# A change to a kernel

A Trainium2 kernel in raw Bass. Each change is traced through the code before it is run; then its result is given, and at the end why.

## The inputs

From the reference program:

~~~python
kernel_name = 'mk_metaformer_d1_conv_nchw128_b10ce7'
~~~

The reference program's inputs, by name, type and shape:

~~~text
x: float32 [2, 128, 64, 64]
L0_conv_b1_offw: float32 [2, 128, 1, 1]
L0_conv_b1_offb: float32 [2]
L0_conv_b1_modw: float32 [1, 128, 1, 1]
L0_conv_b1_modb: float32 [1]
L0_conv_b1_regw: float32 [256, 128, 1, 1]
L0_conv_b1_gng: float32 [256]
L0_conv_b1_gnb: float32 [256]
L0_conv_b2_offw: float32 [2, 128, 1, 1]
L0_conv_b2_offb: float32 [2]
L0_conv_b2_modw: float32 [1, 128, 1, 1]
L0_conv_b2_modb: float32 [1]
L0_conv_b2_regw: float32 [256, 128, 1, 1]
L0_conv_b2_gng: float32 [256]
L0_conv_b2_gnb: float32 [256]
L0_conv_b3_offw: float32 [18, 128, 3, 3]
L0_conv_b3_offb: float32 [18]
L0_conv_b3_modw: float32 [9, 128, 3, 3]
L0_conv_b3_modb: float32 [9]
L0_conv_b3_regw: float32 [256, 128, 3, 3]
L0_conv_b3_gng: float32 [256]
L0_conv_b3_gnb: float32 [256]
L0_conv_b4_offw: float32 [98, 128, 7, 7]
L0_conv_b4_offb: float32 [98]
L0_conv_b4_modw: float32 [49, 128, 7, 7]
L0_conv_b4_modb: float32 [49]
L0_conv_b4_regw: float32 [256, 128, 7, 7]
L0_conv_b4_gng: float32 [256]
L0_conv_b4_gnb: float32 [256]
L0_conv_pool_w: float32 [256, 128, 1, 1]
L0_conv_pool_gng: float32 [256]
L0_conv_pool_gnb: float32 [256]
L0_conv_fuse_w: float32 [128, 1280, 1, 1]
L0_conv_fuse_gng: float32 [128]
L0_conv_fuse_gnb: float32 [128]
L0_ffn_sigma: float32 [16]
L0_ffn_phi: float32 [4096, 16]
L0_ffn_M_u: float32 [4, 3, 128, 128]
L0_ffn_M_phi_plus: float32 [4, 16, 128, 128]
L0_ffn_M_phi_minus: float32 [4, 16, 128, 128]
L0_ffn_log_weights: float32 [4]
L0_ffn_gumbel: float32 [4]
~~~

## The kernel

This version passes the check below. Parts that the changes do not touch are left out, as marked.

~~~python
import concourse.bass as bass
from concourse import mybir
from contextlib import ExitStack
B, C, H, W = 2, 128, 64, 64
HW = H * W
O = 256
TAPS = 49 + 9 + 1 + 1
BRANCHES = ((0, 49), (49, 1), (50, 1), (51, 9))
NBR = len(BRANCHES)
PAD = 3
HP = H + 2 * PAD
TS = H + 3
# ... lines 13 to 19 stand in the diff
HALF = HW // 2
SEG = 4
S = 16
NB = HALF // S
NF = NB
# ... lines 25 to 37 left out
class Steps:
    def __init__(self, eng, sem, base=0):
        self.eng, self.sem, self.base, self.n = eng, sem, base, 0
    def then(self, ins):
        self.n += 1
        ins.then_inc(self.sem, 1)
        self.eng.wait_ge(self.sem, self.base + self.n)
def flat(ap):
    n = len(ap.shape) - 1
    names = " ".join("abcdef"[:n])
    return ap.rearrange(f"p {names} -> p ({names})")
def stage_normalise(nc, x, tables, ident, eps6, xpart, xn, w_om, wom):
    ctx = ExitStack()
    with ctx:
        sb = lambda name, shape, dt=F32: ctx.enter_context(nc.sbuf_tensor(name, shape, dt))
        sem = lambda name: ctx.enter_context(nc.semaphore(name))
        BANKS = 4
        xg = [sb(f"xg{i}", [C, CH]) for i in range(GI)]
        xt = [sb(f"xt{i}", [128, 4, C]) for i in range(GI)]
        stats = sb("ln_stats", [128, GI, 4, 6])
        mv = sb("ln_mv", [128, GI, 4, 2])
        sd = sb("ln_sd", [128, GI, 4])
        rs = sb("ln_rs", [128, GI, 4])
        zero = sb("zero", [TS, 2 * 4 * C])
        xnpad = sb("xnpad", [C, HP, HP])
# ... lines 63 to 67 left out
        x_loaded = [sem(f"x_loaded{i}") for i in range(GI)]
# ... lines 69 to 73 left out
        xn_turned = sem("xn_turned")
        xn_copied = sem("xn_copied")
        summed = sem("x_summed")
        table_written = sem("table_written")
        wom_loaded = sem("wom_loaded")
        xn_stored = sem("xn_stored")
        grid = tables[0].rearrange("(y x) s -> y x s", x=TS)
        work = ExitStack()
        block = work.enter_context(nc.Block())
        def write_table(q, i, half):
            src = xt[i][64 * half:64 * half + 64, :, :]
            for slot, (dy, dx) in enumerate(((0, 0), (0, 1), (1, 0), (1, 1))):
                y0 = 8 * i + half + 2 - dy
                dst = grid[y0:y0 + 7:2, 2 - dx:2 - dx + W, slot * C:(slot + 1) * C]
                q.dma_start(dst.rearrange("t x c -> x t c"), src).then_inc(table_written, 16)
        @block.gpsimd
        def _(pool):
            pool.memset(zero[:], 0.0).then_inc(zero_set, 1)
            pool.memset(xnpad[:], 0.0).then_inc(pad_zeroed, 1)
        @block.sync
        def _(sp):
# ... lines 95 to 101 left out
            sp.dma_start(wom[:], w_om).then_inc(wom_loaded, 16)
            sp.wait_ge(border_written, 64)
            for i in range(GI):
                sp.wait_ge(xn_ready, i + 1)
                write_table(sp, i, 0)
                sp.wait_ge(xn_copied, i + 1)
                lo = 0 if i == 0 else 8 * i + PAD
                hi = HP if i == GI - 1 else 8 * i + PAD + 8
                sp.dma_start(xn[0][:, lo:hi, :], xnpad[:, lo:hi, :]).then_inc(xn_stored, 16)
            sp.wait_ge(table_written, 16 * 8 * GI)
            sp.wait_ge(xn_stored, 16 * GI)
            sp.wait_ge(wom_loaded, 16)
        @block.tensor
        def _(pe):
# ... lines 116 to 124 left out
            for i in range(GI):
                pe.wait_ge(xn_ready, i + 1)
                if i >= BANKS:
                    pe.wait_ge(xn_copied, i - BANKS + 1)
                for j in range(4):
                    last = nc.tensor.transpose(ps_n[i % BANKS][:, 128 * j:128 * j + 128], xt[i][:, j, :], ident[:, :])
                last.then_inc(xn_turned, 1)
# ... lines 132 to 134 left out
        def _(dve):
# ... lines 136 to 144 left out
            def total(i):
                dve.wait_ge(xn_copied, i + 1)
                nc.vector.tensor_reduce(xpart[:, 0, i:i + 1], xnpad[:, 8 * i + PAD:8 * i + PAD + 8, PAD:PAD + W],
                                        AX.XY, ALU.add).then_inc(summed, 1)
# ... lines 149 to 160 left out
            for i in range(GI - 2, GI):
                total(i)
            dve.wait_ge(summed, GI)
        @block.scalar
        def _(act):
            for i in range(GI):
                act.dma_start(xg[i][:, :], x[0, :, i * CH:i * CH + CH]).then_inc(x_loaded[i], 16)
            act.wait_ge(pad_zeroed, 1)
            act.wait_ge(border_written, 64)
            def root(i):
                act.wait_ge(var_ready, i + 1)
                nc.scalar.activation(sd[:, i, :], mv[:, i, :, 1], ACT.Sqrt, bias=eps6[:, 0:1]).then_inc(sd_ready, 1)
            root(0)
            for i in range(GI):
                if i + 1 < GI:
                    root(i + 1)
                act.wait_ge(xn_ready, i + 1)
                write_table(act, i, 1)
                act.wait_ge(xn_turned, i + 1)
                nc.scalar.activation(xnpad[:, 8 * i + PAD:8 * i + PAD + 8, PAD:PAD + W],
                                     ps_n[i % BANKS][:, :].rearrange("p (y x) -> p y x", x=W), ACT.Copy)\
                    .then_inc(xn_copied, 1)
        work.close()
        with nc.Block() as clearing:
            @clearing.sync
            def _(sp):
                for s in x_loaded + [zero_set, border_written, pad_zeroed, x_turned, var_ready, sd_ready,
                                     dve_step, xn_ready, xn_turned, xn_copied, summed, table_written, wom_loaded, xn_stored]:
                    sp.sem_clear(s)
def stage_branches(nc, x, xn, tables, wom, base_om, bias_om, row_off, regw, ident, eps6, om_dram, y_dram, ystats, xpart):
    ctx = ExitStack()
    with ctx:
        sb = lambda name, shape, dt=F32: ctx.enter_context(nc.sbuf_tensor(name, shape, dt))
        sem = lambda name: ctx.enter_context(nc.semaphore(name))
# ... lines 195 to 201 stand in the diff
        fl = sb("fl", [128, 2, TAPS])
        gt = sb("gt", [128, 2, TAPS])
        fr = sb("fr", [128, 2, TAPS])
        a = sb("a", [128, 2, TAPS])
        om_next = sb("om_next", [128, 5, TAPS])
# ... lines 207 to 212 stand in the diff
        yb = [sb(f"yb{h}", [128, 2, CH]) for h in range(3)]
        YB = (0, 1, 2, 1)
        xw = sb("xw", [128, CH])
        xnp = sb("xnp", [C, 8, HP])
        stats1 = sb("stats1", [128, 4, 6])
        mv1 = sb("mv1", [128, 4, 2])
        sd1 = sb("sd1", [128, 4])
        rs1 = sb("rs1", [128, 4])
# ... lines 221 to 231 stand in the diff
        sig_ready = sem("sig_ready")
        sig_used = sem("sig_used")
        step = sem("om_step")
# ... lines 235 to 241 stand in the diff
        paired = sem("paired")
        blended = sem("blended")
        turned = sem("turned")
# ... lines 245 to 257 left out
        xn_turned = sem("x1_xn_turned")
        xn_copied = sem("x1_xn_copied")
        xn_summed = sem("x1_xn_summed")
        xn_stored = sem("x1_xn_stored")
        table_written = sem("x1_table_written")
# ... lines 263 to 289 stand in the diff
            return om[0][:, m, c, :] if c < 2 else omw[0][:, 3 * m + c - 2, :]
        @block.sync
# ... lines 292 to 303 stand in the diff
                    .then_inc(spilled, 16)
            def load_om(g):
                sp.wait_ge(spilled, 16 * (4 * g + 4 - AHEAD))
                sp.wait_ge(blended, (g - 1) * TAPS + RING)
# ... lines 308 to 315 left out
            def load_x(c):
                sp.wait_ge(table_written, 16 * 8 * c)
                if c:
                    sp.wait_ge(xn_turned, c)
                sp.dma_start(xw[:, :], x[1, :, c * CH:c * CH + CH]).then_inc(x_loaded, 16)
            def write_table(c):
                sp.wait_ge(xn_ready, c + 1)
                for half in range(2):
                    for slot, (dy, dx) in enumerate(((0, 0), (0, 1), (1, 0), (1, 1))):
                        y0 = 8 * c + half + 2 - dy
                        dst = far[y0:y0 + 7:2, 2 - dx:2 - dx + W, slot * C:(slot + 1) * C]
                        sp.dma_start(dst.rearrange("t x c -> x t c"), xt1[64 * half:64 * half + 64, :, :])\
                            .then_inc(table_written, 16)
# ... lines 329 to 337 stand in the diff
                sp.dma_start(far[y:y + 2, :, :].rearrange("y x s -> (y x s)").rearrange("(p n) -> p n", p=TS),
                             zeros[0:TS, :]).then_inc(far_written, 16)
            for c in (0, TS - 2):
                sp.dma_start(far[2:TS - 2, c:c + 2, :].rearrange("y x s -> y (x s)"), zeros[0:TS - 4, :])\
                    .then_inc(far_written, 16)
# ... lines 343 to 365 stand in the diff
                    load_om(om_at[n])
                if k == 55:
                    for br in range(NBR - 1):
# ... lines 369 to 372 left out
                if c is not None:
                    load_x(c)
                if n == X_FIRST:
                    sp.wait_ge(far_written, 64)
                    sp.sem_inc(stored[2], 16)
                c = chunk_at(n, 5)
                if c is not None:
                    write_table(c)
                c = chunk_at(n, 8)
                if c is not None:
                    store_xn(c)
            for h in range(3):
                sp.wait_ge(stored[h], 16 + 16 * YB.count(h) * NG)
        @block.gpsimd
        def _(pool):
            pool.memset(yb[2][0:TS, :, :], 0.0).then_inc(border_zeroed, 1)
            pool.memset(xnp[:], 0.0).then_inc(pad_zeroed, 1)
            def gather(g, k, j):
                pool.indirect_dma_start(G[k % RING][:, j, :], None, tables[g // GI],
                                        bass.IndirectOffsetOnAxis(ap=om[g % 2][:, j, 0, k:k + 1].bitcast(I32), axis=0))\
# ... lines 393 to 397 left out
            for n in range(RING, NT):
                g, k = divmod(n, TAPS)
                if k == 0:
                    pool.wait_ge(om_loaded[g % 2], 32 * ((g + 1) // 2))
                    if g == GI:
                        pool.wait_ge(table_written, 16 * 8 * GI)
# ... lines 404 to 407 left out
        def _(act):
            act.dma_start(base[:], base_om).then_inc(params, 16)
            act.dma_start(P[:], bias_om.rearrange("(a k) t -> a k t", a=1).to_broadcast([128, 3, TAPS]))\
                .then_inc(params, 16)
            act.dma_start(rowt[:], row_off).then_inc(params, 16)
            act.sem_inc(evacuated, 2)
            def sigmoid(m):
                act.wait_ge(mod_ready, m + 1)
                act.wait_ge(sig_used, m + 1)
                nc.scalar.activation(sg[:, :], P[:, 2, :], ACT.Sigmoid).then_inc(sig_ready, 1)
            def corner0(n):
                g, k = divmod(n, TAPS)
                act.wait_ge(gathered[k % RING], (n // RING) * 64 + 64)
                for j in range(4):
                    last = nc.scalar.activation(G[k % RING][:, j, 0:C], G[k % RING][:, j, 0:C], ACT.Copy,
                                                scale=om[g % 2][:, j, 1, k:k + 1])
                last.then_inc(first_corner, 1)
            def copy_out(n):
# ... lines 426 to 428 left out
                nc.scalar.activation(sT[n % 2][:, :], ps_t[n % 2][:, :], ACT.Copy).then_inc(copied, 1)
            def evacuate(g, br):
                act.wait_ge(summed, g * TAPS + ends[br])
                n = YB.count(YB[br])
                act.wait_ge(stored[YB[br]], g * (16 * n) + 16 * (YB[:br].count(YB[br]) + 1))
                act.wait_ge(measured, g * NBR + (2 if br < NBR - 1 else br + 1))
# ... lines 435 to 440 stand in the diff
            def copy_x(c):
                act.wait_ge(xn_turned, c + 1)
                act.wait_ge(xn_stored, 16 * (2 + c))
                if c:
                    act.wait_ge(xn_summed, c)
                nc.scalar.activation(xnp[:, :, PAD:PAD + W], ps_s[:, :, :].rearrange("p j (y x) -> p (j y) x", x=W),
                                     ACT.Copy).then_inc(xn_copied, 1)
            for m in range(AHEAD):
                sigmoid(m)
            for n in range(NT + LAG + 1):
                g, k = divmod(n, TAPS)
                if n < NT:
                    corner0(n)
                if k - LAG in ends[:NBR - 1]:
                    evacuate(g, ends.index(k - LAG))
                if k == LAG and g:
# ... lines 457 to 465 stand in the diff
                c = chunk_at(n, 6)
                if c is not None:
                    copy_x(c)
        @block.vector
        def _(dve):
            dve.sem_inc(blended, RING)
            dve.sem_inc(measured, 2)
            dve.sem_inc(sig_used, 1)
            dve.wait_ge(params, 48)
            nc.vector.tensor_tensor(base[:], base[:], P[:], ALU.add).then_inc(base_ready, 1)
            dve.wait_ge(base_ready, 1)
            ROW_STEPS, WEIGHT_STEPS = 10, 4
            PER = ROW_STEPS + WEIGHT_STEPS
            row = a[:, 0, :]
# ... lines 480 to 486 stand in the diff
                st.then(nc.vector.tensor_scalar(P[:, 0:2, :], P[:, 0:2, :], 0.0, float(H + 2), ALU.max, ALU.min))
                st.then(nc.vector.tensor_copy(pi[:], P[:, 0:2, :]))
                st.then(nc.vector.tensor_copy(fl[:], pi[:]))
                st.then(nc.vector.tensor_tensor(gt[:], fl[:], P[:, 0:2, :], ALU.is_gt))
                st.then(nc.vector.tensor_tensor(fl[:], fl[:], gt[:], ALU.subtract))
                st.then(nc.vector.tensor_tensor(fr[:], P[:, 0:2, :], fl[:], ALU.subtract))
                st.then(nc.vector.scalar_tensor_tensor(row, fl[:, 0, :], float(TS), fl[:, 1, :], ALU.mult, ALU.add))
                if m > AHEAD:
                    dve.wait_ge(spilled, 16 * (m - AHEAD))
                st.then(nc.vector.tensor_copy(plane(m, 0).bitcast(I32), row))
                assert st.n == ROW_STEPS
            def weights(m):
                st = Steps(dve, step, m * PER + ROW_STEPS)
# ... lines 500 to 502 left out
                dve.sem_inc(sig_used, 1)
# ... lines 504 to 510 left out
                dve.sem_inc(offsets_ready, 1)
            def blend(n):
                g, k = divmod(n, TAPS)
                part = lambda lo, hi: G[k % RING][:, :, lo * C:hi * C].rearrange("p j (c d) -> p j c d", c=hi - lo)
                whole = lambda c: G[k % RING][:, :, c * C:(c + 1) * C]
                dve.wait_ge(gathered[k % RING], (n // RING) * 64 + 64)
                nc.vector.scalar_tensor_tensor(part(1, 4), part(1, 4), 1.0,
# ... lines 518 to 522 left out
                nc.vector.scalar_tensor_tensor(part(0, 2), part(2, 4), 1.0, part(0, 2), ALU.mult, ALU.add)\
# ... lines 524 to 526 left out
                nc.vector.scalar_tensor_tensor(acc[n % 3][:, :, :], whole(1), 1.0, whole(0), ALU.mult, ALU.add)\
# ... lines 528 to 533 left out
            ln = Steps(dve, ln_step)
# ... lines 535 to 549 left out
            def total_x(c):
                dve.wait_ge(xn_copied, c + 1)
                nc.vector.tensor_reduce(xpart[:, 1, c:c + 1], xnp[:, :, PAD:PAD + W], AX.XY, ALU.add)\
                    .then_inc(xn_summed, 1)
            for m in range(AHEAD):
                rows(m)
                weights(m)
            for n in range(NT + 5):
# ... lines 558 to 567 stand in the diff
                    for br in range(NBR - 1):
                        measure(g, br)
                if k == 4 and g:
                    measure(g - 1, NBR - 1)
                c = chunk_at(n, 1)
                if c is not None:
                    measure_x(c)
                c = chunk_at(n, 3)
                if c is not None:
                    normalise_x(c)
                c = chunk_at(n, 8)
                if c is not None:
                    total_x(c)
            dve.wait_ge(measured, NBR * NG + 2)
            dve.wait_ge(xn_summed, GI)
# ... lines 583 to 605 stand in the diff
                    pe.wait_ge(copied, n - 1)
                for j in range(4):
                    last = nc.tensor.transpose(ps_t[n % 2][:, 128 * j:128 * j + 128], acc[n % 3][:, j, :], ident[:, :])
                last.then_inc(turned, 1)
            def contract(n):
                g, k = divmod(n, TAPS)
# ... lines 612 to 616 left out
                for half in range(2):
                    last = nc.tensor.matmul(ps_y[:, half, :], R[:, k, 128 * half:128 * half + 128],
                                            sT[n % 2][:, :], start=(k == t0), stop=(k == ends[br] - 1))
                last.then_inc(summed, 1)
            def turn_x(c):
                pe.wait_ge(x_loaded, 16 * (c + 1))
                if c:
                    pe.wait_ge(xn_copied, c)
                for j in range(4):
                    last = nc.tensor.transpose(ps_s[:, j, :], xw[:, 128 * j:128 * j + 128], ident[:, :])
                last.then_inc(x_turned, 1)
            def turn_xn(c):
                pe.wait_ge(xn_ready, c + 1)
# ... lines 630 to 639 stand in the diff
                if n >= LAG and ended:
                    contract(n - LAG)
# ... lines 642 to 650 stand in the diff
                c = chunk_at(n, 5)
                if c is not None:
# ... lines 653 to 658 stand in the diff
    st.then(nc.vector.tensor_scalar(var, var, 0.0, None, ALU.max))
    dve.sem_inc(ready, 1)
    dve.wait_ge(act_sem, 1)
    st.then(nc.vector.reciprocal(sd, sd))
# ... lines 663 to 665 left out
def stage_fuse(nc, gate, y_dram, ystats, xpart, pool_w, fuse_w, gnp, gnf, blk16, blk8, eps5, fu, fa, fb):
    ctx = ExitStack()
    with ctx:
        sb = lambda name, shape, dt=F32: ctx.enter_context(nc.sbuf_tensor(name, shape, dt))
        sem = lambda name: ctx.enter_context(nc.semaphore(name))
# ... lines 671 to 688 left out
        yin = [sb(f"yin{h}", [128, 2 * NBR, CH]) for h in range(YR)]
        fstats = sb("fstats", [C, NG * 6])
# ... lines 691 to 696 left out
        ps_s = ctx.enter_context(nc.psum_tensor("ps_s", [128, 2, 64], F32))
        ps_f = [ctx.enter_context(nc.psum_tensor(f"ps_f{h}", [C, CH], F32)) for h in range(YR)]
        params = sem("f_params")
        step = sem("f_step")
# ... lines 701 to 719 left out
        block = ctx.enter_context(nc.Block())
        view = lambda t: t.rearrange("p (b n) -> p b n", b=B)
        @block.sync
        def _(sp):
            sp.dma_start(pw[:], pool_w).then_inc(params, 16)
            sp.dma_start(fw[:], fuse_w).then_inc(params, 16)
            sp.dma_start(gp[:], gnp).then_inc(params, 16)
            sp.dma_start(gf[:], gnf).then_inc(params, 16)
            with sp.Fori(0, NG // YR) as i:
                for h in range(YR):
                    sp.wait_ge(fused, i * YR + h + 1)
                    sp.dma_start(yin[h][:], y_dram[bass.ds(i * YR + h, 1), :, :, :, :]
                                 .rearrange("g b h p n -> (g p) (b h) n")).then_inc(y_loaded[h], 16)
        @block.tensor
        def _(pe):
            pe.sem_inc(fused, YR)
# ... lines 736 to 758 left out
            nc.tensor.matmul(ps_s[:, 0, 0:2 * B], blk8[:, :], flat(fme[:]), start=True, stop=True).then_inc(fgm_ready, 1)
        @block.scalar
        def _(act):
            act.sem_inc(fu_ready, YR)
# ... lines 763 to 766 left out
            act.sem_inc(gate, 1)
            with act.Fori(0, B) as b:
                with act.Fori(0, GI // YR) as i:
                    k = b * (GI // YR) + i
                    def copy_out(h):
                        act.wait_ge(fused, k * YR + h + 1 + YR)
                        act.sem_inc(gate, 1)
                        nc.scalar.activation(fu[:, bass.ds(b * HW + i * (YR * CH) + h * CH, CH)], ps_f[h][:, :],
                                             ACT.Identity, bias=bias5[:, bass.ds(b, 1)]).then_inc(fu_ready, 1)
                    for h in range(YR):
                        act.wait_ge(y_loaded[h], k * 16 + 16)
                        act.sem_inc(gate, 1)
# ... lines 779 to 789 left out
        def _(dve):
# ... lines 791 to 810 left out
            dve.sem_inc(ab_ready, 1)
# ... lines 812 to 817 left out
            with dve.Fori(0, NG // YR) as i:
                for h in range(YR):
                    dve.wait_ge(fu_ready, i * YR + h + 1 + YR)
                    dve.sem_inc(gate, 1)
                    nc.vector.bn_stats(fstats[:, bass.ds(i * (6 * YR) + h * 6, 6)],
                                       fu[:, bass.ds(i * (YR * CH) + h * CH, CH)]).then_inc(fu_measured, 1)
            dve.wait_ge(fu_measured, NG)
# ... lines 825 to 829 left out
            nc.vector.tensor_tensor(fme[:, 1, :], fme[:, 1, :], fmv[:, :, 1], ALU.add).then_inc(fme_ready, 1)
# ... lines 831 to 834 left out
def stage_sum(nc, gate, x, fu, fa, fb, accum):
    ctx = ExitStack()
    with ctx:
        sb = lambda name, shape, dt=F32: ctx.enter_context(nc.sbuf_tensor(name, shape, dt))
        sem = lambda name: ctx.enter_context(nc.semaphore(name))
        xg = [sb(f"t_xg{h}", [C, CH]) for h in range(2)]
        rb = [sb(f"t_rb{h}", [C, CH]) for h in range(2)]
        pair = lambda name: [sem(f"{name}{h}") for h in range(2)]
# ... lines 843 to 845 left out
        block = ctx.enter_context(nc.Block())
# ... lines 847 to 849 left out
        def _(sp):
            with sp.Fori(0, B) as b:
                with sp.Fori(0, NH) as i:
                    for h in range(2):
                        sp.wait_ge(t_added[h], b * NH + i + 1)
                        sp.dma_start(xg[h][:, :], x[bass.ds(b, 1), :, bass.ds(i * (2 * CH) + h * CH, CH)]
                                     .rearrange("b c n -> (b c) n")).then_inc(x_loaded[h], 16)
        @block.scalar
        def _(act):
            with act.Fori(0, B) as b:
                with act.Fori(0, NH) as i:
                    for h in range(2):
                        act.wait_ge(t_added[h], b * NH + i + 1)
                        act.sem_inc(gate, 1)
                        nc.scalar.activation(rb[h][:, :], fu[:, bass.ds(b * HW + i * (2 * CH) + h * CH, CH)], ACT.Relu,
                                             bias=fb[:, bass.ds(b, 1)], scale=fa[:, bass.ds(b, 1)])\
                            .then_inc(relu_ready[h], 1)
        @block.vector
        def _(dve):
            for h in range(2):
                dve.sem_inc(t_added[h], 1)
            with dve.Fori(0, B) as b:
                with dve.Fori(0, NH) as i:
                    for h in range(2):
                        k = b * NH + i
                        dve.wait_ge(x_loaded[h], k * 16 + 16)
                        dve.wait_ge(relu_ready[h], k + 1)
                        by_block = lambda t: t[:, :].rearrange("c (n s p) -> c p s n", s=S, p=2)
                        nc.vector.tensor_tensor(
                            accum[:, bass.ds(b * 2, 2), :, bass.ds(i * (2 * NC) + h * NC, NC)],
                            by_block(rb[h]), by_block(xg[h]), ALU.add).then_inc(t_added[h], 1)
def stage_tokens(nc, ident, eps5, accum, uT, dft, dft_edge, spec_dram):
    ctx = ExitStack()
    with ctx:
        sb = lambda name, shape, dt=F32: ctx.enter_context(nc.sbuf_tensor(name, shape, dt))
        sem = lambda name: ctx.enter_context(nc.semaphore(name))
# ... lines 886 to 892 left out
        hi = [sb(f"spec_hi{h}", [128, 2, CH], F32R) for h in range(2)]
        lo = [sb(f"spec_lo{h}", [128, 2, CH], F32R) for h in range(2)]
# ... lines 895 to 916 left out
        step = sem("t_step")
        block = ctx.enter_context(nc.Block())
# ... lines 919 to 926 left out
        def _(sp):
            sp.dma_start(fwd[:], dft.rearrange("n (h m) -> n h m", h=2)).then_inc(params, 16)
            sp.dma_start(fwd_edge[:], dft_edge.rearrange("n (h m) -> n h m", h=2)).then_inc(params, 16)
            for n, (b, p, q) in enumerate(chunks):
                sp.wait_ge(lo_ready, n + 1)
                for half in range(2):
                    for h, t, _ in PARTS:
                        sp.dma_start(bins(b, half, h, (S + 1) * p + 4 * q, 4),
                                     t[n % 2][:, half, :].bitcast(F32)).then_inc(spec_stored[n % 2], 16)
                if p == 1 and q == QS - 1:
                    sp.wait_ge(elo_ready, b + 1)
                    for half in range(2):
                        for h, _, t in PARTS:
                            sp.dma_start(bins(b, half, h, S, 1), t[:, b, half, :].bitcast(F32))\
                                .then_inc(edge_stored, 16)
            for h in range(2):
                sp.wait_ge(spec_stored[h], 6 * 16 * (NCH // 2))
            sp.wait_ge(edge_stored, 6 * 16 * B)
        @block.gpsimd
        def _(pool):
            pool.memset(uT[:, :, 0, 0:1], 0.0).then_inc(edge_zeroed, 1)
        @block.scalar
        def _(act):
# ... lines 950 to 952 left out
            def copy_out(n):
# ... lines 954 to 965 left out
                if p == 1 and q == QS - 1:
                    act.wait_ge(edge_done, b + 1)
                    nc.scalar.activation(ehi[:, b, :, :], ps_e[:, :, :], ACT.Copy).then_inc(ehi_ready, 1)
# ... lines 969 to 1052 left out
def stage_mixtures(nc, phi, dft_taps, m_phi, m_u, sigma, logw, gumbel, accum, uT, mh, ml, hot, kern_dram, t_dram):
    ctx = ExitStack()
    with ctx:
        sb = lambda name, shape, dt=F32: ctx.enter_context(nc.sbuf_tensor(name, shape, dt))
        sem = lambda name: ctx.enter_context(nc.semaphore(name))
# ... lines 1058 to 1074 left out
        pair = lambda name: [sem(f"{name}{h}") for h in range(2)]
        params = sem("s_params")
        phi_loaded = sem("phi_loaded")
        step = sem("s_step")
# ... lines 1079 to 1093 left out
        block = ctx.enter_context(nc.Block())
# ... lines 1095 to 1125 left out
        def _(act):
            act.wait_ge(params, 64)
            act.wait_ge(z_ready, 1)
            nc.scalar.activation(ys[:], lw[:], ACT.Exp, bias=sm[:, 1:2]).then_inc(e_ready, 1)
            nc.scalar.activation(sg[:], sg[:], ACT.Sqrt).then_inc(sig_rooted, 1)
            act.wait_ge(sig_rooted, 1)
            nc.scalar.activation(sg[:], sg[:], ACT.Sqrt).then_inc(sig_rooted, 1)
            for n, (q, c) in enumerate(kernels):
                act.wait_ge(k_done, n + 1)
                nc.scalar.activation(khi[:, q, c, :], ps_k[n % 2][:, :], ACT.Copy).then_inc(k_high, 1)
            act.wait_ge(sig_rooted, 2)
            for k in range(KF):
                c, n = divmod(k, KC)
                act.wait_ge(mt_ready, c + 1)
                nc.scalar.activation(mh[:, :, k, :], mt[c % 2][:, :, n, :], ACT.Copy, scale=sg[:, k:k + 1])\
                    .then_inc(m_rounded, 1)
        @block.vector
        def _(dve):
            dve.sem_inc(added, 2)
# ... lines 1145 to 1174 left out
            def add_regions(hi):
                nonlocal n
                while n < hi:
# ... lines 1178 to 1180 left out
                    nc.vector.tensor_tensor(acc, acc, ps_m[n % 2][:, :, :], ALU.add).then_inc(added, 1)
# ... lines 1182 to 1202 left out
        def _(pe):
# ... lines 1204 to 1210 left out
            for n, (b, p, q) in enumerate(regions):
                pe.wait_ge(added, n + 1)
                for lo, hi, seg in SEGMENTS:
                    for lag in range(3):
                        src, shift = (p - lag) % 2, (p - lag) // 2
# ... lines 1216 to 1220 left out
def stage_spectral(nc, gate, spec_dram, kern_dram, y2_dram, mh, ml, ident):
    ctx = ExitStack()
    with ctx:
        sb = lambda name, shape, dt=F32: ctx.enter_context(nc.sbuf_tensor(name, shape, dt))
        sem = lambda name: ctx.enter_context(nc.semaphore(name))
# ... lines 1226 to 1237 left out
        convolved = sem("sp_convolved")
# ... lines 1239 to 1245 left out
        block = ctx.enter_context(nc.Block())
        SRC = ((0, 2), (1, 0))
        QROW = 2 * 2 * S * KF
        y2_tiles = y2_dram.rearrange("(i t f) p r s e -> i t (f p r s) e", t=4, f=2)
        @block.sync
        def _(sp):
            with sp.Fori(0, B) as b:
                with sp.Fori(0, NF // FG) as g:
                    i = b * (NF // FG) + g
                    for c in range(2):
                        for j in range(FG):
                            sp.wait_ge(convolved, i * (2 * SLOTS) + (SLOTS * c + 2 * j + 2))
                            src = bass.AP(tensor=kern_dram.tensor, offset=c * (QROW // 2),
                                          ap=[[3 * 4 * QROW, NF], [KF, S], [2 * QROW, 6], [QROW, 2], [1, S * KF]])
                            sp.dma_start(tt[j][:, :, :].bitcast(F32), src[bass.ds(g * FG + j, 1), :, :, :, :]
                                         .rearrange("f s h r n -> (f s) h r n")).then_inc(t_loaded[j], 16)
        @block.gpsimd
        def _(pool):
            with pool.Fori(0, NI) as i:
                for j in range(FG):
                    pool.wait_ge(convolved, i * (2 * SLOTS) + (2 * j + 2))
                    for lo, s0, n in ((0, 0, 1), (1, S, 2)):
                        src = bass.AP(tensor=spec_dram.tensor, offset=s0 * C,
                                      ap=[[3 * 2 * EX * C, B * NF], [C, S], [EX * C, 6], [1, n * C]])
                        pool.dma_start(ut[j][:, lo:lo + n, :].rearrange("p a d -> p (a d)").bitcast(F32),
                                       src[bass.ds(i * FG + j, 1), :, :, :]
                                       .rearrange("f s h d -> (f s) h d")).then_inc(u_loaded[j], 16)
# ... lines 1273 to 1275 left out
        def _(act):
            def high(i, c, n):
                act.wait_ge(convolved, i * (2 * SLOTS) + (SLOTS * (c + 1) + n + 1))
                if n == 0:
                    act.wait_ge(mixed, i * 2 + (c + 1))
                act.sem_inc(gate, 1)
                nc.scalar.activation(vh[c][:, n, :, :], spread(ps_v[n % BANKS]), ACT.Copy).then_inc(v_high, 1)
            def copy_y(i, q):
                act.wait_ge(mixed, i * 2 + 4)
                act.sem_inc(gate, 1)
                nc.scalar.activation(yo[:, :], ps_y[q][:, :], ACT.Copy).then_inc(y_copied, 1)
            def copy_yt(i):
                act.wait_ge(y_turned, i + 1)
                act.wait_ge(y_stored, i * 16 + 16)
                act.sem_inc(gate, 1)
                nc.scalar.activation(yt[:, :, :], ps_r[:, :, :], ACT.Copy).then_inc(yt_copied, 1)
# ... lines 1292 to 1294 left out
            act.sem_inc(y_copied, 2)
            act.sem_inc(yt_copied, 1)
            act.sem_inc(y_stored, 16)
# ... lines 1298 to 1322 left out
        def _(dve):
            dve.sem_inc(v_low, BANKS)
            with dve.Fori(0, NI) as i:
                for c in range(2):
                    for n in range(SLOTS):
                        dve.wait_ge(v_high, i * (2 * SLOTS) + (SLOTS * c + n + 1))
                        nc.vector.tensor_tensor(vl[c][:, n, :, :], spread(ps_v[n % BANKS]),
                                                vh[c][:, n, :, :].bitcast(F32), ALU.subtract).then_inc(v_low, 1)
        @block.tensor
        def _(pe):
            pe.sem_inc(convolved, SLOTS)
            pe.sem_inc(mixed, 2)
            def convolve(i, c, n):
                j, p = divmod(n, 2)
                if p == 0:
                    if c == 0:
                        pe.wait_ge(u_loaded[j], i * 32 + 32)
                    pe.wait_ge(t_loaded[j], i * 32 + 16 * (c + 1))
                pe.wait_ge(v_low, i * (2 * SLOTS) + (SLOTS * c + n + 1))
                nc.tensor.matmul(ps_v[n % BANKS][:, :], ut[j][:, SRC[c][p], :], tt[j][:, :, :].rearrange("p r n -> p (r n)"),
                                 start=True, stop=True).then_inc(convolved, 1)
# ... lines 1344 to 1377 left out
def stage_output(nc, y2_dram, t_dram, idft, hot, out):
    ctx = ExitStack()
    with ctx:
        sb = lambda name, shape, dt=F32: ctx.enter_context(nc.sbuf_tensor(name, shape, dt))
        sem = lambda name: ctx.enter_context(nc.semaphore(name))
# ... lines 1383 to 1385 left out
        PS = 2 * S // PARTS
# ... lines 1387 to 1392 left out
        step = sem("out_step")
# ... lines 1394 to 1398 left out
        block = ctx.enter_context(nc.Block())
# ... lines 1400 to 1402 left out
        def _(sp):
            sp.dma_start(inv[:], idft).then_inc(inv_loaded, 16)
            for n, (b, c) in enumerate(parts):
                p, s0 = c // PC, PS * (c % PC)
                if n >= PARTS:
                    sp.wait_ge(inverted, n - PARTS + 1)
                for h in range(2):
                    src = y2_dram[b * NF + 64 * h:b * NF + 64 * h + 64, p, :, s0:s0 + PS, :]
                    sp.dma_start(yd[c][:, h, :, :].rearrange("m s e -> m (s e)"),
                                 src.rearrange("f r s e -> f r (s e)")).then_inc(y_loaded[c], 16)
            for b in range(B):
                sp.wait_ge(added, PARTS * (b + 1))
                for half in range(2):
                    sp.dma_start(out[b, :, HW // 2 * half:HW // 2 * (half + 1)],
                                 ob[b][:, HW // 2 * half:HW // 2 * (half + 1)]).then_inc(o_stored, 16)
            sp.wait_ge(o_stored, 16 * 2 * B)
        @block.scalar
        def _(act):
            for n, (b, c) in enumerate(parts):
                p, s0 = c // PC, PS * (c % PC)
                if n >= PARTS:
                    act.wait_ge(added, n - PARTS + 1)
                act.dma_start(acc[c][:, :, :].rearrange("e s n -> e (s n)"),
                              t_dram[:, 2 * b + p, (S - PS - s0) * NB:(S - s0) * NB]).then_inc(acc_loaded[c], 16)
# ... lines 1427 to 1447 left out
        def _(pe):
            pe.wait_ge(inv_ready, 1)
            for n, (b, c) in enumerate(parts):
                pe.wait_ge(y_loaded[c], 32 * (b + 1))
                if n >= 4:
                    pe.wait_ge(added, n - 3)
                for s in range(PS):
                    for h in range(2):
                        last = nc.tensor.matmul(ps_i[n % 4][:, PS - 1 - s, :], yd[c][:, h, s, :], reach[:, h, :],
                                                start=(h == 0 and s % 4 == 0), stop=(h == 1), skip_group_check=True)
                last.then_inc(inverted, 1)
def program(nc, d):
    ctx = ExitStack()
    with ctx:
        sb = lambda name, shape, dt=F32: ctx.enter_context(nc.sbuf_tensor(name, shape, dt))
        tables = [nc.dram_tensor(f"table{b}", (TROWS, 4 * C), F32, kind="Internal").ap() for b in range(B)]
        xn = [nc.dram_tensor(f"xn{b}", (C, HP, HP), F32, kind="Internal").ap() for b in range(B)]
        om_dram = nc.dram_tensor("om_dram", (NG, 128, 4, 5, TAPS), F32, kind="Internal").ap()
        spec_dram = nc.dram_tensor("spec_dram", (B * NF, 3, 2, EX, C), F32, kind="Internal").ap()
        kern_dram = nc.dram_tensor("kern_dram", (NF, 3, 4, 2, 2 * S * KF), F32, kind="Internal").ap()
        y2_dram = nc.dram_tensor("y2_dram", (B * NF, 2, 2, S, C), F32, kind="Internal").ap()
        t_dram = nc.dram_tensor("t_dram", (C, 2 * B, HALF), F32, kind="Internal").ap()
        y_dram = nc.dram_tensor("y_dram", (NG, NBR, 2, 128, CH), F32, kind="Internal").ap()
        ident = sb("ident", [128, 128])
# ... lines 1472 to 1483 left out
            def _(sp):
                for t, name in ((ident, "ident"), (blk16, "blk16"), (blk8, "blk8")):
                    sp.dma_start(t[:], d[name]).then_inc(const_loaded, 16)
                sp.wait_ge(const_loaded, 48)
            @block.gpsimd
            def _(pool):
                pool.memset(eps6[:], 1e-6)
                pool.memset(eps5[:], 1e-5)
        with nc.sbuf_tensor("wom", [C, 49, 3, TAPS], F32) as wom:
# ... lines 1493 to 1498 left out
        with nc.sbuf_tensor("accum", [C, 2 * B, S, NB], F32) as accum:
            with nc.sbuf_tensor("uT", [C, 2 * B, S + 1, NB], F32) as uT:
                with nc.sbuf_tensor("fu", [C, B * HW], F32) as fu:
# ... lines 1502 to 1509 left out
def kernel(**inputs):
# ... lines 1511 to 1514 left out
    P = "L0_conv_"
# ... lines 1516 to 1520 left out
    base = np.zeros((128, 3, TAPS), f)
    regw = np.zeros((C, TAPS, O), f)
    p = np.arange(128)
    t0 = 0
    for name, k in (("b4", 7), ("b1", 1), ("b2", 1), ("b3", 3)):
        n, lo = k * k, (7 - k) // 2
# ... lines 1527 to 1531 left out
        ky, kx = np.divmod(np.arange(n), k)
# ... lines 1533 to 1580 left out
~~~

## The check

Each version is built for the chip and then run in the instruction-level simulator with its race detector on. The run must end, and the outputs must be finite and agree with the reference within bounds. A version can fail by a data race, a semaphore race, a deadlock, NaN or inf, wrong values, a read of memory that it has not written, or a refusal by the build. The simulator fills memory that was never written with NaN and refuses most reads of bytes that still belong to an earlier tile.

## Change 1, to the kernel above

~~~diff
--- before.py
+++ after.py
@@ -13,7 +13,9 @@
 TROWS = TS * TS
 CH = 512
 GI = HW // CH
-RR = 10
+HR = CH // W + 2 * PAD
+REST = 3 * TAPS - 128
+WIN_TAP = 35
 NG = B * GI
 RING = 6
 KF = 16
@@ -195,7 +197,9 @@
         pair = lambda name: [sem(f"{name}{h}") for h in range(2)]
         base = sb("base", [128, 3, TAPS])
         rowt = sb("rowt", [128, NG * 4])
-        win = sb("win", [C, 7, RR + 1, W])
+        xr = [sb(f"xr{h}", [C, HR, HP]) for h in range(2)]
+        cT = sb("cT", [128, CH])
+        cT2 = sb("cT2", [REST, CH])
         P = sb("P", [128, 3, TAPS])
         sg = sb("sg", [128, TAPS])
         pi = sb("pi", [128, 2, TAPS], I32)
@@ -207,6 +211,7 @@
         om = [sb(f"om{h}", [128, 4, 2, TAPS]) for h in range(2)]
         omw = [sb(f"omw{h}", [128, 4 * 3, TAPS]) for h in range(2)]
         R = sb("R", [C, TAPS, O])
+        first_win = flat(R[:, WIN_TAP:TAPS, :])[:, 0:7 * HR * W].rearrange("c (k r x) -> c k r x", k=7, r=HR)
         G = [sb(f"G{s}", [128, 4, 4 * C]) for s in range(RING)]
         acc = [sb(f"acc{h}", [128, 4, C]) for h in range(3)]
         sT = [sb(f"sT{h}", [C, CH]) for h in range(2)]
@@ -221,11 +226,16 @@
         xt1 = xw[:, :].rearrange("p (j c) -> p j c", j=4)
         ps_y = ctx.enter_context(nc.psum_tensor("ps_y", [128, 2, CH], F32))
         ps_t = [ctx.enter_context(nc.psum_tensor(f"ps_t{h}", [C, CH], F32)) for h in range(2)]
-        ps_o = [ctx.enter_context(nc.psum_tensor(f"ps_o{h}", [128, 3, 128], F32)) for h in range(2)]
+        ps_c = ctx.enter_context(nc.psum_tensor("ps_c", [128, CH], F32))
+        ps_c2 = ctx.enter_context(nc.psum_tensor("ps_c2", [REST, CH], F32))
+        ps_o = ctx.enter_context(nc.psum_tensor("ps_o", [128, 3 * TAPS], F32))
         ps_s = ctx.enter_context(nc.psum_tensor("ps_side", [128, 4, C], F32))
         params = sem("om_params")
         base_ready = sem("base_ready")
-        rows_loaded = pair("rows_loaded")
+        win_loaded = pair("win_loaded")
+        xr_loaded = pair("xr_loaded")
+        convolved = sem("convolved")
+        cT_copied = sem("cT_copied")
         om_done = sem("om_done")
         om_read = sem("om_read")
         mod_ready = sem("mod_ready")
@@ -235,7 +245,7 @@
         offsets_ready = sem("offsets_ready")
         spilled = sem("om_spilled")
         om_loaded = pair("om_loaded")
-        r_loaded = sem("r_loaded")
+        r_loaded = pair("r_loaded")
         gathered = [sem(f"gathered{s}") for s in range(RING)]
         first_corner = sem("first_corner")
         weighted = sem("weighted")
@@ -263,27 +273,40 @@
         ln_step = sem("x1_step")
         NT = NG * TAPS
         NTILE = NG * 4
-        TILE_STEPS = 11
         AHEAD = 4
         LAG = 2
         X_FIRST, X_STEP = 14, 28
-        block = ctx.enter_context(nc.Block())
+        work = ExitStack()
+        block = work.enter_context(nc.Block())
         ends = [t0 + n for t0, n in BRANCHES]
         centre = 24
         conv_taps = sorted(range(49), key=lambda t: (t != centre, t))
-        PAIRS = HP // 2
         far = tables[1].rearrange("(y x) s -> y x s", x=TS)
         def columns(t):
             ky, kx = divmod(t, 7)
             return TAPS if 2 <= ky <= 4 and 2 <= kx <= 4 else 49
-        def tile_at(n, late):
-            m, i = divmod(n - late, TILE_STEPS)
-            return m + AHEAD if i == 0 and 0 <= m < NTILE - AHEAD else None
+        SPAN = [0, 36] + [52] * (NG - 2)
+        BEGIN = [0, 1] + [44 + 56 * i for i in range(NG - 2)]
+        def share_at(n):
+            for gr in range(1, NG):
+                i = n - BEGIN[gr]
+                if 0 <= i < SPAN[gr]:
+                    return gr, 49 * i // SPAN[gr], 49 * (i + 1) // SPAN[gr]
+            return None
+        def group_at(n, late):
+            for gr in range(1, NG):
+                if n == BEGIN[gr] + SPAN[gr] + late:
+                    return gr
+            return None
+        def tile_at(n, late, step):
+            for gr in range(1, NG):
+                j, i = divmod(n - BEGIN[gr] - SPAN[gr] - late, step)
+                if i == 0 and 0 <= j < 4:
+                    return 4 * gr + j
+            return None
         def chunk_at(n, late):
             c, i = divmod(n - X_FIRST - late, X_STEP)
             return c if i == 0 and 0 <= c < GI else None
-        def rows_count(p):
-            return sum(16 * (2 + (q % 5 == 0)) for q in range(p % 2, p + 1, 2))
         def plane(m, c):
             if m >= AHEAD:
                 return om_next[:, c, :]
@@ -292,12 +315,17 @@
         def _(sp):
             for h in range(2):
                 sp.sem_inc(stored[h], 16)
-            def load_rows(p):
-                b, q = divmod(p, PAIRS)
-                s = 2 * (p % 5)
-                for row, slot in ((0, s), (1, s + 1)) if s else ((0, s), (1, s + 1), (0, RR)):
-                    src = bass.AP(tensor=xn[b].tensor, offset=(2 * q + row) * HP, ap=[[HP * HP, C], [1, 7], [1, W]])
-                    sp.dma_start(win[:, :, slot, :], src).then_inc(rows_loaded[p % 2], 16)
+            def load_win(r):
+                src = bass.AP(tensor=xn[0].tensor, offset=r * HP, ap=[[HP * HP, C], [1, 7], [1, W]])
+                sp.dma_start(first_win[:, :, r, :], src).then_inc(win_loaded[r // 8], 16)
+            def load_xr(gr):
+                b, i = divmod(gr, GI)
+                if gr >= 3:
+                    sp.wait_ge(convolved, gr - 2)
+                if gr == GI:
+                    sp.wait_ge(xn_stored, 16 * (2 + GI))
+                sp.dma_start(flat(xr[gr % 2][:]), xn[b][:, 8 * i:8 * i + HR, :].rearrange("c y x -> c (y x)"))\
+                    .then_inc(xr_loaded[gr % 2], 16)
             def spill(m):
                 sp.wait_ge(offsets_ready, m + 1)
                 sp.dma_start(om_dram[m // 4, :, m % 4, :, :].rearrange("p a t -> p (a t)"), flat(om_next[:]))\
@@ -329,9 +357,11 @@
             def store_xn(c):
                 sp.wait_ge(xn_copied, c + 1)
                 sp.dma_start(xn[1][:, 8 * c + PAD:8 * c + PAD + 8, :], xnp[:, :, :]).then_inc(xn_stored, 16)
-            for p in range(5):
-                load_rows(p)
-            sp.dma_start(R[:], regw).then_inc(r_loaded, 16)
+            for r in range(HR):
+                load_win(r)
+            sp.dma_start(R[:, 0:WIN_TAP, :], regw[:, 0:WIN_TAP, :]).then_inc(r_loaded[0], 16)
+            for gr in (1, 2):
+                load_xr(gr)
             sp.wait_ge(border_zeroed, 1)
             zeros = flat(yb[2][:])
             for y in (0, TS - 2):
@@ -343,23 +373,15 @@
             sp.wait_ge(pad_zeroed, 1)
             for lo in (0, HP - PAD):
                 sp.dma_start(xn[1][:, lo:lo + PAD, :], xnp[:, 0:PAD, :]).then_inc(xn_stored, 16)
-            om_at = {max((g - 1) * TAPS + 4, 4 * TILE_STEPS * g + 6): g for g in range(1, NG)}
-            for t in range(1, AHEAD):
-                sp.wait_ge(om_done, t)
-                load_rows(t + 4)
+            sp.wait_ge(om_done, AHEAD)
+            sp.dma_start(R[:, WIN_TAP:TAPS, :], regw[:, WIN_TAP:TAPS, :]).then_inc(r_loaded[1], 16)
+            om_at = {max((g - 1) * TAPS + 4, BEGIN[g] + SPAN[g] + 13): g for g in range(1, NG)}
             for n in range(NT + 5):
                 g, k = divmod(n, TAPS)
-                m = tile_at(n, 0) if n else AHEAD
-                if m is not None:
-                    sp.wait_ge(om_done, m)
-                    b, t = divmod(m - 1, NTILE // 2)
-                    for q in range(t, t + 1 if t < NTILE // 2 - 1 else PAIRS):
-                        p = PAIRS * b + q + 5
-                        if p < 2 * PAIRS:
-                            if p == PAIRS:
-                                sp.wait_ge(xn_stored, 16 * (2 + GI))
-                            load_rows(p)
-                m = tile_at(n, TILE_STEPS + 4)
+                gr = group_at(n, 1)
+                if gr is not None and gr + 2 < NG:
+                    load_xr(gr + 2)
+                m = tile_at(n, 6, 2)
                 if m is not None:
                     spill(m)
                 if n in om_at:
@@ -435,6 +457,12 @@
                 for half in range(2):
                     last = nc.scalar.activation(yb[YB[br]][:, half, :], ps_y[:, half, :], ACT.Copy)
                 last.then_inc(evacuated, 1)
+            def copy_conv(gr):
+                act.wait_ge(convolved, gr)
+                if gr > 1:
+                    act.wait_ge(om_done, 4 * gr)
+                nc.scalar.activation(cT[:, :], ps_c[:, :], ACT.Copy)
+                nc.scalar.activation(cT2[:, :], ps_c2[:, :], ACT.Copy).then_inc(cT_copied, 1)
             def root_x(c):
                 act.wait_ge(var_ready, c + 1)
                 nc.scalar.activation(sd1[:, :], mv1[:, :, 1], ACT.Sqrt, bias=eps6[:, 0:1]).then_inc(sd_ready, 1)
@@ -457,9 +485,12 @@
                     evacuate(g - 1, NBR - 1)
                 if LAG <= n < NT + LAG:
                     copy_out(n - LAG)
-                m = tile_at(n, TILE_STEPS + 2)
+                m = tile_at(n, 5, 2)
                 if m is not None:
                     sigmoid(m)
+                gr = group_at(n, 1)
+                if gr is not None:
+                    copy_conv(gr)
                 c = chunk_at(n, 2)
                 if c is not None:
                     root_x(c)
@@ -480,7 +511,7 @@
             def rows(m):
                 st = Steps(dve, step, m * PER)
                 dve.wait_ge(om_done, m + 1)
-                st.then(nc.vector.tensor_tensor(P[:], ps_o[m % 2][:, :, 0:TAPS], base[:], ALU.add))
+                st.then(nc.vector.tensor_tensor(P[:], ps_o[:, :].rearrange("p (a t) -> p a t", a=3), base[:], ALU.add))
                 dve.sem_inc(om_read, 1)
                 dve.sem_inc(mod_ready, 1)
                 st.then(nc.vector.tensor_scalar(P[:, 0, :], P[:, 0, :], rowt[:, m:m + 1], 0.0, ALU.add, ALU.max))
@@ -558,10 +589,10 @@
                 g, k = divmod(n, TAPS)
                 if n < NT:
                     blend(n)
-                m = tile_at(n, TILE_STEPS + 1)
+                m = tile_at(n, 4, 2)
                 if m is not None:
                     rows(m)
-                m = tile_at(n, TILE_STEPS + 3)
+                m = tile_at(n, 5, 2)
                 if m is not None:
                     weights(m)
                 if k == 54:
@@ -583,23 +614,40 @@
         @block.tensor
         def _(pe):
             pe.sem_inc(turned, 3)
-            pe.sem_inc(om_read, 2)
-            def convolve(m, lo, hi):
-                b, t = divmod(m, NTILE // 2)
-                if lo == 0:
-                    p = PAIRS * b + t + (4 if t == 0 else 3)
-                    for q in (p - 1, p):
-                        pe.wait_ge(rows_loaded[q % 2], rows_count(q))
-                    pe.wait_ge(om_read, m + 1)
-                for tap in conv_taps[lo:hi]:
+            pe.sem_inc(om_read, 1)
+            def convolve_first(m):
+                pe.wait_ge(win_loaded[0], 16 * 8)
+                if m:
+                    pe.wait_ge(win_loaded[1], 16 * (HR - 8))
+                pe.wait_ge(om_read, m + 1)
+                out = ps_o[:, :].rearrange("p (a t) -> p a t", a=3)
+                for tap in conv_taps:
                     ky, kx = divmod(tap, 7)
-                    s = (HP * b + 2 * t + ky) % RR
-                    last = nc.tensor.matmul(ps_o[m % 2][:, :, 0:columns(tap)],
-                                            win[:, kx, s:s + 2, :].rearrange("c y x -> c (y x)"),
+                    last = nc.tensor.matmul(out[:, :, 0:columns(tap)],
+                                            first_win[:, kx, 2 * m + ky:2 * m + ky + 2, :].rearrange("c y x -> c (y x)"),
                                             wom[:, tap, :, 0:columns(tap)], start=(tap == centre),
                                             stop=(tap == conv_taps[-1]), skip_group_check=True)
+                last.then_inc(om_done, 1)
+            def convolve(gr, lo, hi):
+                if lo == 0:
+                    pe.wait_ge(xr_loaded[gr % 2], 16 * ((gr + 1) // 2))
+                    if gr > 1:
+                        pe.wait_ge(cT_copied, gr - 1)
+                for tap in range(lo, hi):
+                    ky, kx = divmod(tap, 7)
+                    rows = xr[gr % 2][:, ky:ky + 8, kx:kx + W]
+                    cols = wom[:, tap, :, :].rearrange("c a t -> c (a t)")
+                    nc.tensor.matmul(ps_c[:, :], cols[:, 0:128], rows, start=(tap == 0), stop=(tap == 48))
+                    last = nc.tensor.matmul(ps_c2[:, :], cols[:, 128:128 + REST], rows, start=(tap == 0), stop=(tap == 48))
                 if hi == 49:
-                    last.then_inc(om_done, 1)
+                    last.then_inc(convolved, 1)
+            def turn_conv(m):
+                gr, j = divmod(m, 4)
+                pe.wait_ge(cT_copied, gr)
+                pe.wait_ge(om_read, m + 1)
+                nc.tensor.transpose(ps_o[:, 0:128], cT[:, 128 * j:128 * j + 128], ident[:, :])
+                nc.tensor.transpose(ps_o[:, 128:128 + REST], cT2[:, 128 * j:128 * j + 128],
+                                    ident[0:REST, 0:REST]).then_inc(om_done, 1)
             def turn(n):
                 pe.wait_ge(blended, n + 1 + RING)
                 if n >= 2:
@@ -630,10 +678,9 @@
                 for j in range(4):
                     last = nc.tensor.transpose(ps_s[:, j, :], xt1[:, j, :], ident[:, :])
                 last.then_inc(xn_turned, 1)
-            share = lambda i: 49 * i // (TILE_STEPS - 1)
             for m in range(AHEAD):
-                convolve(m, 0, 49)
-            pe.wait_ge(r_loaded, 16)
+                convolve_first(m)
+            pe.wait_ge(r_loaded[0], 16)
             for n in range(NT):
                 g, k = divmod(n, TAPS)
                 ended = k in [(e + 1) % TAPS for e in ends]
@@ -642,9 +689,14 @@
                 turn(n)
                 if n >= LAG and not ended:
                     contract(n - LAG)
-                m, i = divmod(n, TILE_STEPS)
-                if m < NTILE - AHEAD and i:
-                    convolve(m + AHEAD, share(i - 1), share(i))
+                part = share_at(n)
+                if part is not None and part[1] < part[2]:
+                    convolve(*part)
+                m = tile_at(n, 3, 2)
+                if m is not None:
+                    turn_conv(m)
+                if n == WIN_TAP - 2:
+                    pe.wait_ge(r_loaded[1], 16)
                 c = chunk_at(n, 0)
                 if c is not None:
                     turn_x(c)
@@ -653,6 +705,12 @@
                     turn_xn(c)
             for n in range(NT - LAG, NT):
                 contract(n)
+        work.close()
+        with nc.Block() as clearing:
+            @clearing.sync
+            def _(sp):
+                for s in [xn_turned, xn_copied, xn_summed, xn_stored, table_written, ln_step]:
+                    sp.sem_clear(s)
 def group_affine(dve, act_sem, st, sq, var, sd, a, b, gm, gamma, beta, ready, nc):
     st.then(nc.vector.tensor_tensor(sq, gm[:, 0, :], gm[:, 0, :], ALU.mult))
     st.then(nc.vector.tensor_tensor(var, gm[:, 1, :], sq, ALU.subtract))
~~~

### Trace

1. Hunks in order.
- Constants: `RR` goes; `HR = 8 + 6 = 14`, `REST = 180 - 128 = 52`, `WIN_TAP = 35`.
- SBUF: `win` goes; `xr[0..1]` [128,14,70], `cT` [128,512] and `cT2` [52,512] come.
- `first_win` aliases `R[:, 35:60, :]` as [7,14,64].
- PSUM: two `ps_o` become `ps_c`, `ps_c2` and one `ps_o` [128,180]. Semaphores: `rows_loaded` goes; pairs `win_loaded`, `xr_loaded`, `r_loaded`, plus `convolved`, `cT_copied`.
- Schedule: `SPAN`, `BEGIN`, `share_at`, `group_at`, new `tile_at`; the block moves under `work`.
- SP: `load_win`, `load_xr`, R loaded in two parts, new `om_at`, spill at `tile_at(n,6,2)`.
- ACT: `copy_conv`, sigmoid at late 5. DVE: `rows` at 4, `weights` at 5, reading `ps_o`.
- PE: `convolve_first`, `convolve`, `turn_conv`, `om_read` seed 1, `r_loaded[1]` wait at n = 33.
- A clearing block for six semaphores.

2. Does PSUM still hold everything? A partition has 8 banks of 2 KiB. Before the change:
- `ps_y` [128,2,512] fp32 is 4096 B.
- `ps_t` is 2 × 2048.
- `ps_o` is 2 × 1536.
- `ps_s` [128,4,128] is 2048.
- The total is 13312 B, or 7 banks.

After the change:
- `ps_y` 4096 (banks 0-1) and `ps_t` 4096 (banks 2-3).
- `ps_c` 2048 (bank 4).
- `ps_c2` 2048 per partition (bank 5), even with 52 partitions.
- `ps_o` 720 (bank 6) and `ps_s` 2048 (bank 7).
- Byte sum: 4096+4096+2048+2048+720+2048 = 15056 of 16384.

With bank alignment that is 8 of 8. Packed tightly, `ps_s` would start at 13008, and its third 512 B slice, 14032 to 14544, would cross 14336. The passing layout had `ps_s` behind 2×1536, at 11264 if packed, which gives no crossing for the slices of `ps_s`. The Trainium skill does not say how raw Bass aligns PSUM tensors. On the printed lines it fits.

3. SBUF per partition. `win` was 7·11·64·4 = 19712 B. New: 2·14·70·4 = 7840, plus 2048 and 2048, total 11936. Usage shrinks by 7776 B.

4. Semaphore count. Removed: 2. Added: 2+2+1+1+1 = 7, a net gain of 5. Some of this stage's own declarations are left out, so no total can be formed.

5. The alias in R. The region holds 25·256 = 6400 elements and `first_win` takes 7·14·64 = 6272.
- `load_win(r)` for r = 0..13 reads offset r·70 + kx + x, at most 13·70+6+63 = 979, inside 4900.
- Rows 0-7 give `win_loaded[0]` 128 and rows 8-13 give `win_loaded[1]` 96. Both waits are the full counts.
- m=0 reads rows 0..7, and m=3 reads rows 6..13.
- Can the R reload overwrite windows still being read? `sp.wait_ge(om_done, AHEAD)` precedes it. The fourth increment sits on the last matmul of m=3, and the Trainium skill's "TensorE: Matmul & The Clock Gate" states that matmuls complete in program order.
- The first read of tap 35 is `contract(35)` at n=37. It follows `pe.wait_ge(r_loaded[1], 16)` at n=33.

6. `ps_o` with a single buffer. The seed is 1 and writer m waits for `om_read >= m+1`, so it needs the seed plus m reads.
- m=1 waits for `rows(0)`'s increment, which follows `st.then` on the add and so its completion.
- `rows(m)` waits for `om_done >= m+1`: four from `convolve_first`, then one per `turn_conv` for m = 4..63.
- In `convolve_first` the centre tap has `start=True` and 60 columns per plane, covering all 180. Later taps accumulate.
- The two transposes write columns 0:128 and 128:180, 720 B in one bank, and neither accumulates. The second takes `cT2[:, 128j:128j+128]` (52×128) with `ident[0:52,0:52]` and gives 128×52, which matches.

7. The group schedule. NG=16, NT=960. E(gr) = BEGIN+SPAN gives E1=37, E2=96, E3=152, and E15 = 44+56·13+52 = 824.
- `share_at`: group 1 covers n=1..36 with taps 0..48. Group 2 covers n=44..95 with 49 taps over 52 steps; empty shares are skipped.
- `lo == 0` must fire once. i=0 gives (0,0), which is skipped, and i=1 gives (0,1). For group 1, i=0 gives (0,1) and i=1 gives (1,2).
- The last step of group 2 gives (48,49), so `convolved` is incremented once per group.
- `turn_conv` for group 1 runs at 40, 42, 44, 46; `rows` at 41..47; sigmoid and weights at 42..48; spill at 43..49.

8. `ps_c` and `cT` reuse.
- `copy_conv(gr)` waits for `convolved >= gr`, and for gr>1 for `om_done >= 4gr`, which is reached after `turn_conv(4gr-1)`, the last reader of the old `cT`.
- `convolve(gr)` waits for `cT_copied >= gr-1` before its `start` matmul. `turn_conv` waits for `cT_copied >= gr`.
- The `cT` copy carries no increment of its own. The `cT2` copy behind it does. The Trainium skill's "PSUM — Partial Sum Buffer" calls ScalarE's queue strict FIFO, which is issue order. The passing `evacuate` and `corner0` signal on `last` only, with separate writes, so the detector credits a later completion on that engine. This is likely closed but is the softest point.

9. `xr` slots.
- gr=1 uses `xr[1]` and waits for 16·1. gr=2 uses `xr[0]` and waits for 16·(3//2) = 16. gr=3 waits for 32 on slot 1, and gr=15 for 128 (the eight odd groups).
- `load_xr(3)` at n=38 waits for `convolved >= 1`, after the last read of `xr[1]`.
- Two loads on one slot are never in flight together: load gr follows convolve(gr-2), which waited for the earlier load.
- `load_xr(8)` is issued at E6+1 = 321. The last `store_xn(7)` is at 14+8+196 = 218, and the wait is for the full 160. Later loads follow on SP behind that wait.
- Source rows 8i..8i+13 reach 69 at most.

10. Deadlock across queues.
- In the prologue PE and DVE alternate, and ACT's sigmoid waits on `mod_ready`. SP's zeroing DMAs come before the `om_done` wait and depend only on Pool.
- In the main loop every new wait points at an earlier step on another engine: copy at E+1, turn at E+3, rows at E+4, next turn at E+5.
- `rows(m)` waits for `spilled >= 16(m-4)`, issued on SP at the previous tile's E+6+2(j-1), the same n as this `rows`. That spill needs `weights(m-1)` at the n before, which precedes it on DVE.
- `om_at` gives g=1 at 50 (<60), g=2 at 109 (<120), g=15 at max(844, 837) = 844. Each follows the last spill at E+12.
- `load_om(g)` needs `blended >= (g-1)·60+6`, which comes from steps below (g-1)·60 and so precedes it.

11. Values.
- The moving operand `xr[:, ky:ky+8, kx:kx+64]` gives 512 pixels, one bank. The channel order (a t) over 180 matches the `a=3` view.
- Pixel block j is image rows 2j and 2j+1, the same as tile m.
- `convolve` now reads all 60 columns for outer taps, where `columns` gave 49. `wom` is fully loaded by one DMA. Whether columns 49:60 are zero for those taps is set in host lines left out; the printed `lo = (7 - k) // 2` indicates centred placement.

12. The clearing block runs after `work.close()`. The final values of `table_written`, `xn_stored` and `xn_summed` were waited for inside the block, and every wait on them lies before the block's end.

13. Weighing. No fault follows from the printed lines. The residual risks are PSUM at 8 of 8 banks, the semaphore total and the unseen padding of `wom`. The riskiest new access is the reload of `R[:, 35:60, :]` over `first_win`, closed by `sp.wait_ge(om_done, AHEAD)` and `pe.wait_ge(r_loaded[1], 16)`. The version is expected to pass.

Verdict before the run: it passes the check (chance of passing: 66 in 100).

### Result

The version passed the check. It also gave the right result on a Trainium2 chip.

## Why change 1 passed

A near version failed with a data race:

~~~text
PsumBankConflict: PSUM bank conflict (core 0): DVE READ(ps_o) and the earlier PE WRITE(ps_o) both use PSUM bank 6, partitions 0-31, and nothing orders them: the earlier instruction is PE instruction #123 and engine DVE is only synchronized with PE instructions through #113.
Prior Instruction I-32275 :  PE Matmult out=[dt.float32@ps_o_set+180:[[360, 128], [60, 3], [1, 49]]] in=[dt.float32@wom_set+1440:[[8820, 128], [60, 3], [1, 49]], dt.float32@R_set+10048:[[15360, 128], [1, 128]]] start_tensor_calc=False stop_tensor_calc=False tile_size=(128, 128) tile_position=(0, 0) 
[cut]
~~~

From that version to this one (the hunks that bear on the fault; 3 others are left out):

~~~diff
--- before.py
+++ after.py
@@ -229,5 +229,5 @@
         ps_c = ctx.enter_context(nc.psum_tensor("ps_c", [128, CH], F32))
         ps_c2 = ctx.enter_context(nc.psum_tensor("ps_c2", [REST, CH], F32))
-        ps_o = ctx.enter_context(nc.psum_tensor("ps_o", [128, 2, 3 * TAPS], F32))
+        ps_o = ctx.enter_context(nc.psum_tensor("ps_o", [128, 3 * TAPS], F32))
         ps_s = ctx.enter_context(nc.psum_tensor("ps_side", [128, 4, C], F32))
         params = sem("om_params")
@@ -511,5 +512,5 @@
                 st = Steps(dve, step, m * PER)
                 dve.wait_ge(om_done, m + 1)
-                st.then(nc.vector.tensor_tensor(P[:], ps_o[:, m % 2, :].rearrange("p (a t) -> p a t", a=3), base[:], ALU.add))
+                st.then(nc.vector.tensor_tensor(P[:], ps_o[:, :].rearrange("p (a t) -> p a t", a=3), base[:], ALU.add))
                 dve.sem_inc(om_read, 1)
                 dve.sem_inc(mod_ready, 1)
@@ -614,5 +615,5 @@
         def _(pe):
             pe.sem_inc(turned, 3)
-            pe.sem_inc(om_read, 2)
+            pe.sem_inc(om_read, 1)
             def convolve_first(m):
                 pe.wait_ge(win_loaded[0], 16 * 8)
@@ -620,5 +621,5 @@
                     pe.wait_ge(win_loaded[1], 16 * (HR - 8))
                 pe.wait_ge(om_read, m + 1)
-                out = ps_o[:, m % 2, :].rearrange("p (a t) -> p a t", a=3)
+                out = ps_o[:, :].rearrange("p (a t) -> p a t", a=3)
                 for tap in conv_taps:
                     ky, kx = divmod(tap, 7)
@@ -645,6 +646,6 @@
                 pe.wait_ge(cT_copied, gr)
                 pe.wait_ge(om_read, m + 1)
-                nc.tensor.transpose(ps_o[:, m % 2, 0:128], cT[:, 128 * j:128 * j + 128], ident[:, :])
-                nc.tensor.transpose(ps_o[:, m % 2, 128:128 + REST], cT2[:, 128 * j:128 * j + 128],
+                nc.tensor.transpose(ps_o[:, 0:128], cT[:, 128 * j:128 * j + 128], ident[:, :])
+                nc.tensor.transpose(ps_o[:, 128:128 + REST], cT2[:, 128 * j:128 * j + 128],
                                     ident[0:REST, 0:REST]).then_inc(om_done, 1)
             def turn(n):
~~~

The weakest place is `ps_o`, which PE writes and DVE reads in `rows`. The deciding rule comes from the Trainium skill, "PSUM — Partial Sum Buffer": two engines on one bank and quadrant collide even at different addresses, so the guard must go by bank.

The near version kept two slots, `[128, 2, 3 * TAPS]`, which is 2·180·4 = 1440 B inside one 2 KiB bank, and seeded `pe.sem_inc(om_read, 2)`. With that seed, `pe.wait_ge(om_read, m + 1)` passes at once for m = 0 and m = 1. The message names the write: `ps_o_set+180` is slot 1, and its operand from `R_set` is `first_win`, so it is a matmul of `convolve_first` for an odd m. The read is the add in `rows`, the printed DVE reader of `ps_o`. The offsets fix the tile: `wom_set+1440` is tap 8 (8·180, so ky = kx = 1), and `R_set+10048` is 35·256 + 14·64 + 3·64, window row 2m + 1 = 3, so m = 1. Tap 8 is the tenth matmul of that tile, after the centre and taps 0 to 7, so #113 is the last matmul of tile 0. The pair is tile 1 written against `rows(0)`, which waits only for `om_done >= 1`.

The earlier kernel used the same seed with two separate `ps_o` tensors, likely in a bank each.

This version has one slot and `pe.sem_inc(om_read, 1)`. Writer m now needs m increments from DVE, and each `dve.sem_inc(om_read, 1)` follows the completion wait inside `st.then`. `dve.wait_ge(om_done, m + 1)` orders the other direction. The near version on a chip: not run.

The trace in hindsight. Step 6 decided it: seed 1 plus `pe.wait_ge(om_read, m + 1)` makes PE and DVE alternate on `ps_o`. It argued buffer reuse and did not name the bank rule, which the same wait satisfies.



The pass settles the PSUM fit (step 2; the near message places `ps_o` in bank 6, as laid out there), the semaphore total (step 4), the unsignalled `cT` copy for the checker (step 8), and the `wom` columns for these inputs (step 11).

Steps 4 and 11 rested on left-out lines. Step 8 leaned on the passing `evacuate` and `corner0`, and step 11 guessed from `lo = (7 - k) // 2`.

To carry over. When separate PSUM buffers are merged into one tensor, check whether two slots share a 2 KiB bank and quadrant; if they do, give each slot a bank of its own, or let the seed of the reader's semaphore allow only one outstanding tile, so that PE never writes the bank while DVE may read it.
